# A change to a kernel

A Trainium2 kernel in raw Bass. Each change is traced through the code before it is run; then its result is given, and at the end why.

## The inputs

From the reference program:

~~~python
kernel_name = 'mk_prb_d1_jaxref_r4_50d9b7'
_drawn_inputs = setup_inputs
def setup_inputs(seed: int=0):
    np.random.seed(seed)
    _w = jnp.asarray
    def _L0_attn_setup():
        import jax, jax.numpy as jnp
        import numpy as np
        B, T, D = (8, 1024, 256)
        key = jax.random.key(seed)
        ks = jax.random.split(key, 7)
        s1 = 1.0 / np.sqrt(D)
        return {'x': jax.random.normal(ks[0], (B, T, D), dtype=jnp.float32), 'W1': jax.random.normal(ks[1], (D, D), dtype=jnp.float32) * s1, 'b1': jnp.zeros((D,), dtype=jnp.float32), 'w2': jax.random.normal(ks[2], (1, D), dtype=jnp.float32) * s1, 'b2': jnp.zeros((1,), dtype=jnp.float32), 'Wc': jax.random.normal(ks[3], (D, 2 * D), dtype=jnp.float32) * (1.0 / np.sqrt(2 * D)), 'bc': jnp.zeros((D,), dtype=jnp.float32)}
    _L0_attn_in = _L0_attn_setup()
    def _L0_ffn_setup():
        import jax, jax.numpy as jnp
        import numpy as np
        DIM = 256
        HIDDEN = 768
        SCALE = 1.0 / 127.0
        def _dequant(w_int, dtype):
            return w_int.astype(dtype) * jnp.asarray(SCALE, dtype)
        key = jax.random.key(seed)
        k_x, k_g, k_u, k_d = jax.random.split(key, 4)
        x = jax.random.normal(k_x, (4, 512, DIM), dtype=jnp.float32)
        w_gate = jax.random.randint(k_g, (HIDDEN, DIM), -127, 128, dtype=jnp.int32)
        w_up = jax.random.randint(k_u, (HIDDEN, DIM), -127, 128, dtype=jnp.int32)
        w_down = jax.random.randint(k_d, (DIM, HIDDEN), -127, 128, dtype=jnp.int32)
        return {'x': x, 'w_gate': w_gate, 'w_up': w_up, 'w_down': w_down}
    _L0_ffn_in = _L0_ffn_setup()
    _d = {'L0_attn_x': _L0_attn_in['x'], 'L0_attn_W1': _L0_attn_in['W1'], 'L0_attn_b1': _L0_attn_in['b1'], 'L0_attn_w2': _L0_attn_in['w2'], 'L0_attn_b2': _L0_attn_in['b2'], 'L0_attn_Wc': _L0_attn_in['Wc'], 'L0_attn_bc': _L0_attn_in['bc'], 'L0_ffn_w_gate': _L0_ffn_in['w_gate'], 'L0_ffn_w_up': _L0_ffn_in['w_up'], 'L0_ffn_w_down': _L0_ffn_in['w_down']}
    _x0 = _d['L0_attn_x']
    _d['L0_attn_x'] = jax.random.normal(jax.random.fold_in(jax.random.key(seed), 1), (2, 4096, 256), dtype=_x0.dtype)
    del _x0
    return _d
def setup_inputs(seed=0):
    import zlib
    import numpy as np
    out = dict(_drawn_inputs(seed))
    spreads = {'L0_attn_b1': (0.0, 0.1), 'L0_attn_bc': (0.0, 0.1)}
    factors = {}
    for name, (base, spread) in spreads.items():
        noise = np.random.default_rng([zlib.crc32(name.encode()), seed]).standard_normal(out[name].shape)
        drawn = base * np.exp(spread * noise) if base else spread * noise
        out[name] = jnp.asarray(drawn.astype(out[name].dtype))
    for name, factor in factors.items():
        out[name] = (out[name] * factor).astype(out[name].dtype)
    return out
~~~

## The kernel

This version passes the check below. Parts that the changes do not touch are left out, as marked.

~~~python
from contextlib import ExitStack
import numpy as np
import concourse.bass as bass
from concourse import mybir
F32 = mybir.dt.float32
F16 = mybir.dt.float16
BF16 = mybir.dt.bfloat16
I32 = mybir.dt.int32
ALU = mybir.AluOpType
ACT = mybir.ActivationFunctionType
AX = mybir.AxisListType
P = 128
SEQS, SEQ_LEN, D, HID = 2, 4096, 256, 768
TOKENS = SEQS * SEQ_LEN
BLK = 512
PAIR = 2 * P
NBLK = TOKENS // BLK
BLK_SEQ = SEQ_LEN // BLK
TILES = TOKENS // P
TILES_SEQ = SEQ_LEN // P
KD = D // P
KH = HID // P
EPS = 1e-5
INV127 = float(np.float32(1.0 / 127.0))
TINY = 1e-37
INT_LIMIT = 127.0
FLOAT_LIMIT = 8.0
X_UP = 1024.0
W_UP = 4096.0
WD_DOWN = 2.0 ** -6
BANKS = 8
SG_RING = 3
H_RING = 8
EX_RING = 3
SEED_AHEAD = 2.5
STAT_GROUPS = [[0], [1], [2], [3], [4, 5], [6, 7], [8, 9], [10, 11], [12, 13], [14, 15]]
TE, SE, VE, PO, SY = "TensorE", "ScalarE", "VectorE", "GpSimd", "SyncE"
STEP = {
# ... lines 39 to 54 left out
BRANCH_OF = {TE: "BrT", SE: "BrS", VE: "BrV", PO: "BrG", SY: "BrY"}
OPENS = {"Kp": "Kp", "Lb": "Lb", "Ss": "S", "Gg": "Gg", "Gu": "Gu", "Cs": "C", "M1": "M1", "M2": "M2", "M3": "M3"}
CLOSES = {"Kp": "Fl", "Lb": "Xl", "S": "Sv", "Gg": "Sg", "Gu": "Hl", "D": "Da", "M1": "V1", "M2": "V2", "M3": "V3"}
WHOLE = ("Gg", "Gu", "S", "C", "D")
LAST = NBLK - 1
BEGIN = {TE: 9.6, SE: 2.5, VE: 10.1, PO: 1.0, SY: 31.0}
SENT = {"Kg": 6.8, "Wgh": 6.8, "W1h": 8.2, "K1": 8.2, "Ku": 9.7, "Wuh": 9.7, "Kc": 11.8, "Wch": 11.8, "Wdh": 13.4,
        "Kd": 13.4, "Ke": 13.4}
ONCE = ("B", "R", "T")
AHEAD = ("Ln", "Lb", "Xh", "Xl", "Ss", "S", "Th", "Sv", "Gg", "Sg", "Gu", "H", "Hh", "Hl", "D")
def seeded(i, pr):
    return i >= NBLK - 2
def opened(st):
    kind, i, x = st
    if kind in OPENS:
        return OPENS[kind], i, x
    if (kind == "D" and not seeded(i, x)) or (kind == "Ct" and seeded(i, x)):
        return "D", i, x
    return None
def closing(group):
    kind, i, x = group
    if kind == "C":
        return ("Ct" if seeded(i, x) else "Ca"), i, x
    return CLOSES[kind], i, x
def closed_by(st):
    kind, i, x = st
    if kind in ("Ct", "Ca"):
        return ("C", i, x) if closing(("C", i, x)) == st else None
    for group, last in CLOSES.items():
        if last == kind:
            return group, i, x
    return None
def due_times():
# ... lines 88 to 91 left out
    for i in range(NBLK):
        after = KH * i + KH + 1 if i < LAST else NBLK * KH + 2
        place += [(after + 0.9, ("D", i, 0)), (after + 0.91, ("D", i, 1))]
        turn = 2.0 + 3.6 * (i - 1) if i else -1
        place += [(turn, ("Lb", i, 0)), (turn + 0.3, ("Lb", i, 1))]
        place += [(turn + 1.1, ("S", i, 0)), (turn + 1.5, ("S", i, 1))]
        if i % BLK_SEQ == BLK_SEQ - 1:
# ... lines 99 to 101 left out
    due, end, now = {}, {}, 0.0
    for _, st in sorted(place):
        due[st] = now
        now += STEP[st[0]][1]
        end[st] = now
    for g, blocks in enumerate(STAT_GROUPS):
        if g:
            first = due["Lb", blocks[0], 0]
            for n, i in enumerate(blocks):
                due["B", i, 0], due["B", i, 1] = first - 13.0 + 2.0 * n, first - 12.0 + 2.0 * n
            due["R", g, 0], due["T", g, 0] = first - 8.5, first - 8.4
    for i in range(NBLK):
        for pr in range(2):
# ... lines 115 to 133 left out
    for st, t in {"W1h": -3, "K1": 7, "W1l": -3, "Wgh": 2, "Wuh": -2, "Wdh": 3, "Kg": 7, "Kd": 9, "Ku": 8, "Kc": 9,
                  "Ke": 9, "Kf": 12, "Kp": 12, "Fl": 12, "Wch": 60, "Wcl": 61, "BrT": 12, "BrS": 12, "BrV": 12,
                  "BrG": 12, "BrY": 12}.items():
# ... lines 137 to 144 left out
DUE = due_times()
def needs(st, wide):
    kind, i, x = st
    m = KH * i + x
    if kind in ("W1h", "Wuh"):
        return []
    if kind in ("K1", "Ku", "Kc", "Ke"):
        return [(("Xl", 0, 1), 0)]
    if kind == "Kd":
        return [(("Kd", 0, 0) if x else ("Kg", 0, 1), 0)]
    if kind == "Kg":
        return [(("Kg", 0, 0), 0), (("Ss", 0, 1), 0)] if x else []
    follows = {"Wgh": ["W1h"], "Wch": ["Wgh"], "W1l": ["W1h"], "Wcl": ["W1l", "Wch"], "Wdh": ["Wuh"],
               "Kp": ["Kf"], "Fl": ["Kp"], "BrT": ["Fl"], "BrS": ["Fl"], "BrV": ["Fl"], "BrG": ["Fl", "Wdh"], "BrY": ["Fl"]}
    if kind in follows:
        return [((other, 0, 0), 0) for other in follows[kind]]
    if kind == "Kf":
        return [((other, 0, 0), 0) for other in ("K1", "Ku", "Kc", "Ke")] + [(("Kd", 0, 1), 0)]
    slot = [(("D", (m - H_RING) // KH, 1), 0)] if m >= H_RING + KH else []
# ... lines 164 to 187 left out
    if kind in ("Gg", "Gu"):
# ... lines 189 to 230 left out
class Plan:
    def __init__(self, wide, earlier=()):
        self.wide = wide
        self.earlier = {st[0]: 0 for st in DUE}
        once = [st for st in earlier if st[0] in ONCE or st[0] not in AHEAD]
        for st in earlier:
            self.earlier[st[0]] += st not in once
        self.place, self.before, self.held = {}, {}, dict.fromkeys(range(BANKS))
# ... lines 239 to 243 left out
        self.todo = {e: sorted((st for st in DUE if STEP[st[0]][0] == e and st not in skip), key=DUE.get)
                     for e in (TE, SE, VE, PO, SY)}
        self.order = []
        self.times = {0.0, *BEGIN.values(), *SENT.values(), *(15.0 + 1.6 * i for i in range(NBLK))}
        while any(self.todo.values()):
            now = min(self.times)
            self.times.remove(now)
# ... lines 251 to 255 left out
        for st in [*once, *self.order]:
            counts[st[0]] += 1
            self.count[st] = counts[st[0]]
    def early(self, e):
        mine = [st for st in self.order if STEP[st[0]][0] == e]
        return mine[:mine.index((BRANCH_OF[e], 0, 0))]
    def late(self, e):
        mine = [st for st in self.order if STEP[st[0]][0] == e]
        return mine if self.wide else mine[mine.index((BRANCH_OF[e], 0, 0)) + 1:]
    def ready(self, e, st):
        t = 13.4 + 1.6 * st[1] if st[0] == "B" else SENT.get(st[0], 0.0)
        if not self.wide and (BRANCH_OF[e], 0, 0) not in self.done and st[0] in STEP and not (
                st[0] in SENT or st[0] in ONCE or (st[0] in AHEAD and st[1] < (1 if st[0] in ("Hh", "Hl", "D") else 2)) or STEP[st[0]][0] != e
                or st[0] in ("W1l", "Kf", "Kp", "Fl", BRANCH_OF[e])):
            return None
        for need, into in needs(st, self.wide):
            if need not in self.done:
                return None
            by, when = self.done[need]
            t = max(t, when - into - (0.1 if by == e else 0.0))
        return t
    def ahead(self, st):
        sums = ("S" if st[0] == "Ss" else "C", *st[1:])
        total = 0.0
        for other in self.todo[TE]:
            if DUE[other] >= DUE[sums]:
                break
            total += STEP[other[0]][1]
        return total
    def bank_for(self, st, now):
        if st[0] == "Ct":
            return self.place["C", st[1], st[2]]
        if st[0] == "Kp":
            return BANKS - 1 if self.held[BANKS - 1] is None else None
        onto = st[0] in ("Ss", "Cs")
        keep = not self.wide and ("Kp", 0, 0) not in self.done
        ok = [n for n in range(BANKS - keep) if self.held[n] not in self.open_now and self.freed[n] <= now
              and (self.whole[n] or not onto)]
        return min(ok, key=lambda n: (self.whole[n], self.freed[n])) if ok else None
    def take_one(self, e, now):
        for st in self.todo[e][:80]:
            t = self.ready(e, st)
            if t is None or (t <= now and st[0] in ("Ss", "Cs") and self.ahead(st) > SEED_AHEAD):
                continue
            if t > now:
                self.times.add(t)
            elif opened(st) is None or self.bank_for(st, now) is not None:
                self.start(e, st, now)
                return
# ... lines 305 to 321 left out
FITS = Plan(False)
EARLY = [st for e in BEGIN for st in FITS.early(e)]
ANY = Plan(True, [st for st in EARLY if st in DUE])
def block_kernel(nc, x, w1, wc, wg, wu, wd, biases, w2b2_in, ident_in, tri_in, scratch, out):
    with ExitStack() as ctx:
        def sb(name, shape, dt):
            return ctx.enter_context(nc.sbuf_tensor(name, shape, dt))
        def sem(name):
            return ctx.enter_context(nc.semaphore(name))
        bank = [ctx.enter_context(nc.psum_tensor(f"bank{n}", [P, BLK], F32)) for n in range(BANKS)]
        xres = sb("xres", [P, TILES, D], F32)
# ... lines 333 to 335 left out
        WD_SHARE = KH * D // 2
        n_int, n_w1, n_wc = KH * D, KD * D, 2 * KD * D
        wide = sb("wide", [P, 3 * n_int + n_w1 + n_wc], F32)
        wg32, wu32, wd32 = (wide[:, n * n_int:(n + 1) * n_int] for n in range(3))
        w1_32 = wide[:, 3 * n_int:3 * n_int + n_w1].rearrange("p (k n) -> p k n", k=KD)
# ... lines 341 to 354 left out
        ident = sb("ident", [P, P], F32)
        tri = sb("tri", [P, P], F32)
        ones = sb("ones", [P, P], F32)
        w2b2 = sb("w2b2", [P, D + 1], F32)
        w2b, b2b = w2b2[:, 0:D], w2b2[:, D:D + 1]
        bias = sb("bias", [P, 2 * D], F32)
# ... lines 361 to 377 left out
        flag = sb("flag", [1, 1], I32)
        s_x0 = [sem(f"s_x0_{pr}") for pr in range(2)]
        s_x = [sem(f"s_x{i}") for i in range(NBLK)]
        s_w1, s_wc, s_wg, s_wu, s_wd, s_cst = map(sem, ("s_w1", "s_wc", "s_wg", "s_wu", "s_wd", "s_cst"))
        s_bias, s_ident, s_out, s_er = map(sem, ("s_bias", "s_ident", "s_out", "s_er"))
        s_rows = [sem(f"s_rows{n}") for n in range(2)]
        v_set, v_ok, v_flag, v_bn, v_mv, v_rs, v_rs0, v_xn, v_xlo, v_s, v_h, v_hlo, v_d, v_y, v_sc, v_m, v_w, v_k = map(
            sem, ("v_set", "v_ok", "v_flag", "v_bn", "v_mv", "v_rs", "v_rs0", "v_xn", "v_xlo", "v_s", "v_h", "v_hlo",
                  "v_d", "v_y", "v_sc", "v_m", "v_w", "v_k"))
        a_ok, a_xn, a_x, a_ss, a_s, a_sg, a_h, a_c, a_cs, a_y, a_e, a_w = map(
            sem, ("a_ok", "a_xn", "a_x", "a_ss", "a_s", "a_sg", "a_h", "a_c", "a_cs", "a_y", "a_e", "a_w"))
        p_ok, p_x, p_s, p_g, p_u, p_d, p_y, p_m = map(
            sem, ("p_ok", "p_x", "p_s", "p_g", "p_u", "p_d", "p_y", "p_m"))
        g_rs, g_x, g_ex, g_clo, g_w = map(sem, ("g_rs", "g_x", "g_ex", "g_clo", "g_w"))
        N_CONST = 2
        M_MAX, M_NEG, M_DEN, M_RECIP, M_T = 3, 4, 6, 10, 11
        M_STEPS = M_T
        NEWTON, SEED_STEPS = 3, 3
        ROOT_STEPS, ROOT_STEPS_DVE = 4 * NEWTON + 2, 3 * NEWTON
        MAGIC = float(0x5F3759DF)
        A_W, V_W, G_W = 3, 2, 2
        WARM = 25
        def half(t):
            return t.rearrange("p (a n) -> p a n", a=2)
        def tokens(i, pr):
            return slice(i * BLK + pr * PAIR, i * BLK + (pr + 1) * PAIR)
        def residual(i, pr):
            return xres[:, 4 * i + 2 * pr:4 * i + 2 * pr + 2, :].rearrange("p t d -> p (t d)")
        block = ctx.enter_context(nc.Block())
# ... lines 407 to 420 left out
            def nth(self, kind, i, x):
                return self.plan.count[kind, i, x]
            def xn(self, s, k, t):
                return xt32[:, k, t] if self.wide else xt16[:, s, k, t]
            def ctx(self, s, i, k, t):
                return ex[:, i % EX_RING, k, t] if self.wide else c16[:, i % 2, s, k, t]
            def w1(self, s, k):
                return w1_32[:, k, :] if self.wide else w1_16[:, s, k, :]
            def wc(self, s, k):
                return wc_32[:, k, :] if self.wide else wc_16[:, s, k, :]
            def up(self, which, k, j):
                w = (wg32, wu32) if self.wide else (wg16, wu16)
                return w[which][:, k * HID + j * P:k * HID + (j + 1) * P]
            def down(self, k):
                return (wd32 if self.wide else wd16)[:, k * D:(k + 1) * D]
            def h(self, s, n, t):
                if self.wide:
                    return hw[:, n % H_RING, t]
                return h_first[:, s, n, t] if n < KH else h16[:, s, (n - KH) % H_RING, t]
            def x_ready(self, i, pr):
                return (a_x, self.nth("Xh", i, pr)) if self.wide else (v_xlo, self.nth("Xl", i, pr))
            def h_ready(self, i, j):
                return (v_h, self.nth("H", i, j)) if self.wide else (v_hlo, self.nth("Hl", i, j))
            def ctx_ready(self, i, k):
                return (v_sc, self.nth("Sc", i, k)) if self.wide else (g_clo, self.nth("Cl", i, k))
# ... lines 446 to 464 left out
        def bank_of(pg, kind, i, n):
            return bank[pg.plan.place[kind, i, n]]
        def open_bank(eng, pg, kind, i, n):
            last = pg.plan.before[kind, i, n]
            if last is not None:
                eng.wait_ge(*pg.freed(last))
            return bank_of(pg, kind, i, n)
        def token_rows(a, i, pr=None):
            lo, n = (i * BLK, BLK) if pr is None else (tokens(i, pr).start, PAIR)
            return a[lo:lo + n, :].rearrange("(t p) d -> p t d", p=P)
        def turn(pe, pg, i, pr):
            b = bank_of(pg, "Lb", i, pr)
            pe.wait_ge(*((a_xn, pg.nth("Ln", i, pr)) if i or pg.wide else (v_xn, pr + 1)))
            for k in range(KD):
                for t in range(2):
                    mm = pe.transpose(b[:, (2 * k + t) * P:(2 * k + t + 1) * P],
                                      xnat[:, pr, t, k * P:(k + 1) * P], ident[:, :])
            mm.then_inc(p_x, 1)
        def tensor_step(pe, pg, kind, i, n):
            def onto(dst, lhs, rhs, stop):
                return pe.matmul(dst, lhs, rhs, start=False, stop=stop, skip_group_check=True)
            def scores(i, pr):
                b = bank_of(pg, "S", i, pr)
                if i == 0 and not pg.wide:
                    pe.wait_ge(v_w, 1)
                pe.wait_ge(a_ss, pg.nth("Ss", i, pr))
                pe.wait_ge(*pg.x_ready(i, pr))
                for t in range(2):
                    tok = slice(tokens(i, pr).start + t * P, tokens(i, pr).start + (t + 1) * P)
                    todo = [(k, s) for k in range(KD) for s in pg.passes]
                    for n, (k, (sx, sw)) in enumerate(todo):
                        mm = onto(b[:, t * D:(t + 1) * D], pg.xn(sx, k, tok), pg.w1(sw, k), n == len(todo) - 1)
                mm.then_inc(p_s, 1)
            def hidden(kind, i, j):
# ... lines 499 to 506 left out
                for n, (k, (sx, sw)) in enumerate(todo):
                    mm = pe.matmul(b[:, :], pg.up(which, k, j), pg.xn(sx, k, tok),
                                   start=n == 0, stop=n == len(todo) - 1)
                mm.then_inc(done, 1)
            def down(i, pr):
                if seeded(i, pr):
# ... lines 513 to 526 left out
                            mm = pe.matmul(dst, lhs, rhs, start=n == 0, stop=n == len(todo) - 1)
                        else:
                            mm = onto(dst, lhs, rhs, n == len(todo) - 1)
                mm.then_inc(p_d, 1)
            def combined(i, pr):
                b = bank_of(pg, "C", i, pr)
                if i == 0 and not pg.wide:
                    pe.wait_ge(v_w, V_W)
                pe.wait_ge(a_cs, pg.nth("Cs", i, pr))
                for t in range(2):
                    tok = slice(tokens(i, pr).start + t * P, tokens(i, pr).start + (t + 1) * P)
                    for k in range(KD):
                        for sx, sw in pg.passes:
                            onto(b[:, t * D:(t + 1) * D], pg.xn(sx, k, tok), pg.wc(sw, KD + k), False)
                for k in range(KD):
                    pe.wait_ge(*pg.ctx_ready(i, k))
                    for t in range(2):
                        blk = slice(pr * PAIR + t * P, pr * PAIR + (t + 1) * P)
                        for n, (sx, sw) in enumerate(pg.passes):
                            mm = onto(b[:, t * D:(t + 1) * D], pg.ctx(sx, i, k, blk), pg.wc(sw, k),
                                      k == KD - 1 and n == len(pg.passes) - 1)
                mm.then_inc(p_y, 1)
            if kind == "Lb":
                open_bank(pe, pg, kind, i, n)
# ... lines 551 to 559 left out
            elif kind == "Kp":
                pe.wait_ge(v_ok, 1)
                pe.matmul(bank_of(pg, "Kp", 0, 0)[:, 0:1], ones[:, :], guard[:, 8:9], start=True,
                          stop=True).then_inc(p_ok, 1)
            elif kind == "M1":
                b = open_bank(pe, pg, kind, i, n)
                pe.wait_ge(v_m, M_STEPS * i + M_MAX)
                pe.transpose(b[:, 0:P], mxb[:, :], ident[:, :]).then_inc(p_m, 1)
            elif kind == "M2":
                b = open_bank(pe, pg, kind, i, n)
                pe.wait_ge(a_e, i + 1)
                e = ee[:, i * TILES_SEQ:(i + 1) * TILES_SEQ]
                pe.matmul(b[:, 0:TILES_SEQ], tri[:, :], e, start=True, stop=True)
                pe.matmul(b[:, TILES_SEQ:2 * TILES_SEQ], ones[:, :], e,
                          start=True, stop=True).then_inc(p_m, 1)
            elif kind == "M3":
                b = open_bank(pe, pg, kind, i, n)
                pe.wait_ge(v_m, M_STEPS * i + M_RECIP)
                for q, t in enumerate((sm[:, 1, 0:TILES_SEQ], sm[:, 2, 0:TILES_SEQ])):
                    mm = pe.transpose(b[0:TILES_SEQ, q * P:(q + 1) * P], t, ident[:, :])
                mm.then_inc(p_m, 1)
        def tensor_program(pe, pg):
            if pg.wide:
                pe.wait_ge(a_sg, pg.plan.earlier["Sg"])
                pe.wait_ge(a_s, pg.plan.earlier["Th"])
                pe.wait_ge(a_h, pg.plan.earlier["Hh"])
                pe.wait_ge(v_hlo, pg.plan.earlier["Hl"])
                pe.wait_ge(v_s, pg.plan.earlier["Sv"])
                pe.wait_ge(v_h, pg.plan.earlier["H"])
                pe.wait_ge(v_xlo, pg.plan.earlier["Xl"])
                pe.wait_ge(a_w, A_W + 1)
                pe.wait_ge(v_w, V_W)
# ... lines 592 to 594 left out
        def bias_seed(act, pg, which, b, done):
            row = bias[:, which * D:(which + 1) * D].rearrange("p (t d) -> p t d", t=1)
            act.activation(half(b[:, :]), row.to_broadcast([P, 2, D]), ACT.Copy, scale=pg.sum_up).then_inc(done, 1)
        def scalar_step(act, pg, kind, i, n):
            if kind == "Ln":
                if i:
                    act.wait_ge(p_x, pg.nth("Lb", i - 1, n))
                    act.wait_ge(*root_ready(i))
                else:
                    act.wait_ge(v_w, V_W)
                for t in range(2):
                    c = 4 * i + 2 * n + t
# ... lines 607 to 609 left out
            elif kind == "Xh":
                act.wait_ge(p_x, pg.nth("Lb", i, n))
                dst = xt32[:, :, tokens(i, n)] if pg.wide else xt16[:, 0, :, tokens(i, n)]
                act.activation(dst, half(bank_of(pg, "Lb", i, n)[:, :]), ACT.Copy, scale=pg.x_up).then_inc(a_x, 1)
            elif kind == "Ss":
                if (i, n) == (0, 0):
                    act.wait_ge(s_bias, 16)
                bias_seed(act, pg, 0, open_bank(act, pg, "S", i, n), a_ss)
            elif kind == "Th":
                b = bank_of(pg, "S", i, n)
                act.wait_ge(p_s, pg.nth("S", i, n))
                act.activation(b[:, :], b[:, :], ACT.Tanh, scale=1.0 / pg.sum_up).then_inc(a_s, 1)
            elif kind == "Sg":
                m = KH * i + n
                if m >= SG_RING:
                    act.wait_ge(v_h, pg.nth("H", *divmod(m - SG_RING, KH)))
                act.wait_ge(p_g, pg.nth("Gg", i, n))
                act.activation(sg[:, m % SG_RING, :], bank_of(pg, "Gg", i, n)[:, :], ACT.Silu,
                               scale=pg.silu_scale).then_inc(a_sg, 1)
            elif kind == "Hh" and not pg.wide:
                m = KH * i + n
                if m >= KH + H_RING:
                    act.wait_ge(p_d, pg.nth("D", (m - H_RING) // KH, 1))
                act.wait_ge(v_h, pg.nth("H", i, n))
                act.activation(pg.h(0, m, slice(0, BLK)), bank_of(pg, "Gu", i, n)[:, :], ACT.Copy).then_inc(a_h, 1)
            elif kind == "Cs":
                bias_seed(act, pg, 1, open_bank(act, pg, "C", i, n), a_cs)
            elif kind == "Ct":
                b = bank_of(pg, "C", i, n)
                act.wait_ge(p_y, pg.nth("C", i, n))
                act.activation(b[:, :], b[:, :], ACT.Tanh, scale=1.0 / pg.sum_up).then_inc(a_y, 1)
            elif kind == "Ch" and not pg.wide:
                if i >= 2:
                    act.wait_ge(p_y, pg.nth("C", i - 2, 1))
                else:
                    act.wait_ge(v_w, V_W)
                act.wait_ge(v_sc, pg.nth("Sc", i, n))
                act.activation(pg.ctx(0, i, n, slice(0, BLK)), ex[:, i % EX_RING, n, :], ACT.Copy).then_inc(a_c, 1)
            elif kind == "W1h":
                act.wait_ge(s_w1, 16)
                act.activation(w1_16[:, 0, :, :], w1_32, ACT.Copy, scale=W_UP).then_inc(a_w, 1)
            elif kind == "Wgh":
                act.wait_ge(s_wg, 16)
                act.activation(wg16, wg32.bitcast(I32), ACT.Copy).then_inc(a_w, 1)
            elif kind == "Wch":
                act.wait_ge(s_wc, 16)
                act.activation(wc_16[:, 0, :, :], wc_32, ACT.Copy, scale=W_UP).then_inc(a_w, 1)
            elif kind in ("Kg", "Kd"):
# ... lines 658 to 669 left out
        def scalar_program(act, pg):
            if pg.wide:
                act.wait_ge(p_x, pg.plan.earlier["Lb"])
                act.wait_ge(p_u, pg.plan.earlier["Gu"])
                act.wait_ge(p_d, pg.plan.earlier["D"])
                act.activation(wg32, wg32.bitcast(I32), ACT.Copy, scale=INV127).then_inc(a_w, 1)
            for kind, i, n in pg.plan.late(SE):
                scalar_step(act, pg, kind, i, n)
        def check_reduce(eng, n, w, axis):
            return eng.tensor_reduce(guard[:, n:n + 1], w, axis, ALU.max, apply_absolute_value=True)
        def vector_stats(dve, i, pr):
            done = 2 * i + pr
            dve.wait_ge(s_x[i] if i else s_x0[pr], 16)
            if done >= 2:
                dve.wait_ge(v_mv, done - 1)
            for t in range(2 * pr, 2 * pr + 2):
                ins = dve.bn_stats(stats[:, t, :], xres[:, 4 * i + t, :])
            ins.then_inc(v_bn, 1)
            dve.wait_ge(v_bn, done + 1)
            for t in range(2 * pr, 2 * pr + 2):
                ins = dve.bn_aggr(mv[:, 4 * i + t, :], stats[:, t, :])
            ins.then_inc(v_mv, 1)
        def columns(g):
            return slice(4 * STAT_GROUPS[g][0], 4 * STAT_GROUPS[g][-1] + 4)
        def root_seed(dve, g):
            t, n = columns(g), [SEED_STEPS * g]
            def step(ins):
                n[0] += 1
                ins.then_inc(v_rs, 1)
                dve.wait_ge(v_rs, n[0])
            dve.wait_ge(v_mv, 2 * STAT_GROUPS[g][-1] + 2)
            step(dve.tensor_scalar(veps[:, t], mv[:, t, 1], EPS, None, ALU.add))
            dve.tensor_scalar(minus_half[:, t], veps[:, t], -0.5, None, ALU.mult)
            step(dve.tensor_scalar(seed[:, t], veps[:, t].bitcast(I32), 1, None, ALU.logical_shift_right))
            step(dve.tensor_scalar(rstd[:, t].bitcast(I32), seed[:, t], -1.0, MAGIC, ALU.mult, ALU.add))
        def root_newton(eng, s, g, done):
            t, n = columns(g), [done]
            def step(ins):
                n[0] += 1
                ins.then_inc(s, 1)
                eng.wait_ge(s, n[0])
# ... lines 711 to 723 left out
        def root_ready(i):
            g = next(g for g, blocks in enumerate(STAT_GROUPS) if i in blocks)
            return g_rs, ROOT_STEPS * g
        def normalise_first(dve, pr):
            dve.wait_ge(v_rs0, ROOT_STEPS_DVE)
            for t in range(2):
                c = 2 * pr + t
                ins = dve.tensor_scalar(xnat[:, pr, t, :], xres[:, c, :], mv[:, c, 0:1], rstd[:, c:c + 1],
                                        ALU.subtract, ALU.mult)
            ins.then_inc(v_xn, 1)
        def vector_step(dve, pg, kind, i, n):
            def softmax_start(q):
                def step(ins, n):
                    ins.then_inc(v_m, 1)
                    dve.wait_ge(v_m, M_STEPS * q + n)
                dve.wait_ge(v_s, max(pg.nth("Sv", b, pr) for b in range(BLK_SEQ * q, BLK_SEQ * (q + 1))
                                     for pr in range(2)))
                if q:
                    dve.wait_ge(a_e, q)
                step(dve.tensor_scalar(sm[:, 0, 0:TILES_SEQ], score[:, q * TILES_SEQ:(q + 1) * TILES_SEQ],
                                       b2b, None, ALU.add), 1)
                step(dve.tensor_reduce(sm[:, 3, 0:1], sm[:, 0, 0:TILES_SEQ], AX.X, ALU.max), 2)
                step(dve.tensor_copy(mxb[:, :], sm[:, 3, 0:1].to_broadcast([P, P])), 3)
            def softmax_max(q):
                dve.wait_ge(p_m, 3 * q + 1)
                dve.tensor_reduce(sm[:, 3, 1:2], bank_of(pg, "M1", q, 0)[:, 0:P], AX.X, ALU.max,
                                  negate=True).then_inc(v_m, 1)
            def softmax_shares(q):
                n = [M_STEPS * q + M_NEG]
                def step(ins):
                    n[0] += 1
                    ins.then_inc(v_m, 1)
                    dve.wait_ge(v_m, n[0])
# ... lines 757 to 769 left out
            def softmax_rows(q):
                dve.wait_ge(p_m, 3 * q + 3)
                if q:
                    dve.wait_ge(s_er, 16 * q)
                dve.tensor_copy(erT[:, :, :], half(bank_of(pg, "M3", q, 0)[0:TILES_SEQ, 0:2 * P])).then_inc(v_m, 1)
            if kind == "B":
                vector_stats(dve, i, n)
            elif kind == "R":
                root_seed(dve, i)
            elif kind == "Xl" and not pg.wide:
                dve.wait_ge(a_x, pg.nth("Xh", i, n))
                dve.scalar_tensor_tensor(out=xt16[:, 1, :, tokens(i, n)], in0=half(bank_of(pg, "Lb", i, n)[:, :]),
                                         scalar=X_UP, in1=xt16[:, 0, :, tokens(i, n)],
                                         op0=ALU.mult, op1=ALU.subtract).then_inc(v_xlo, 1)
            elif kind == "Sv":
                if (i, n) == (0, 0):
                    dve.wait_ge(s_cst, 16 * N_CONST)
                dve.wait_ge(a_s, pg.nth("Th", i, n))
                for t in range(2):
                    c = 4 * i + 2 * n + t
                    h = bank_of(pg, "S", i, n)[:, t * D:(t + 1) * D]
                    ins = dve.tensor_tensor_reduce(h, h, w2b, 1.0, 0.0, ALU.mult, ALU.add,
                                                   score[:, c:c + 1])
                ins.then_inc(v_s, 1)
            elif kind == "H":
                m = KH * i + n
                b = bank_of(pg, "Gu", i, n)
                if pg.wide:
# ... lines 798 to 800 left out
                    if m >= H_RING:
                        dve.wait_ge(p_d, pg.nth("D", (m - H_RING) // KH, 1))
                dst = pg.h(0, m, slice(0, BLK)) if pg.wide else b[:, :]
                dve.wait_ge(a_sg, pg.nth("Sg", i, n))
                dve.wait_ge(p_u, pg.nth("Gu", i, n))
                dve.scalar_tensor_tensor(out=dst, in0=b[:, :], scalar=pg.up_scale, in1=sg[:, m % SG_RING, :],
                                         op0=ALU.mult, op1=ALU.mult).then_inc(v_h, 1)
            elif kind == "Hl" and not pg.wide:
                m = KH * i + n
                dve.wait_ge(a_h, pg.nth("Hh", i, n))
                dve.tensor_tensor(pg.h(1, m, slice(0, BLK)), bank_of(pg, "Gu", i, n)[:, :],
                                  pg.h(0, m, slice(0, BLK)), ALU.subtract).then_inc(v_hlo, 1)
            elif kind == "Da":
                dve.wait_ge(p_d, pg.nth("D", i, n))
                dve.tensor_tensor(residual(i, n), bank_of(pg, "D", i, n)[:, :], residual(i, n),
                                  ALU.add).then_inc(v_d, 1)
            elif kind == "Ca":
                dve.wait_ge(a_y, pg.nth("Ct", i, n))
                dve.wait_ge(v_d, pg.nth("Da", i, n))
                dve.tensor_tensor(residual(i, n), bank_of(pg, "C", i, n)[:, :], residual(i, n),
                                  ALU.add).then_inc(v_y, 1)
            elif kind == "Sc":
                first = i % BLK_SEQ == 0
                dve.wait_ge(g_ex, pg.nth("N", i, n))
                dve.wait_ge(s_rows[i % 2], 16 * (i // 2 + 1))
                if not first:
                    dve.wait_ge(v_sc, pg.nth("Sc", i - 1, n))
                t = ex[:, i % EX_RING, n, :]
                dve.tensor_tensor_scan(t, rows[:, i % 2, 1, :], t,
                                       0.0 if first else ex[:, (i - 1) % EX_RING, n, BLK - 1:BLK],
                                       ALU.mult, ALU.add).then_inc(v_sc, 1)
            elif kind == "W1l":
                dve.wait_ge(a_w, 1)
                dve.scalar_tensor_tensor(out=w1_16[:, 1, :, :], in0=w1_32, scalar=W_UP, in1=w1_16[:, 0, :, :],
                                         op0=ALU.mult, op1=ALU.subtract).then_inc(v_w, 1)
            elif kind == "Wcl":
                dve.wait_ge(a_w, A_W)
# ... lines 838 to 871 left out
        def vector_program(dve, pg):
            if pg.wide:
                dve.wait_ge(g_w, 1)
                dve.wait_ge(p_x, pg.plan.earlier["Lb"])
                dve.wait_ge(p_u, pg.plan.earlier["Gu"])
                dve.wait_ge(p_d, pg.plan.earlier["D"])
                dve.tensor_tensor(shift[:, 0:4], mv[:, 0:4, 0], rstd[:, 0:4], ALU.mult).then_inc(v_rs0, 1)
                dve.wait_ge(v_rs0, ROOT_STEPS_DVE + 1)
                dve.tensor_scalar(shift[:, 0:4], shift[:, 0:4], -1.0, None, ALU.mult)
                dve.tensor_scalar(wu32, wu32.bitcast(I32), INV127, None, ALU.mult).then_inc(v_w, 1)
            for kind, i, n in pg.plan.late(VE):
                vector_step(dve, pg, kind, i, n)
        def pool_step(pool, pg, kind, i, k):
# ... lines 885 to 912 left out
            elif kind == "Cl" and not pg.wide:
                pool.wait_ge(a_c, pg.nth("Ch", i, k))
                pool.tensor_tensor(pg.ctx(1, i, k, slice(0, BLK)), ex[:, i % EX_RING, k, :],
                                   pg.ctx(0, i, k, slice(0, BLK)), ALU.subtract).then_inc(g_clo, 1)
        def pool_program(pool, pg):
            if pg.wide:
                pool.tensor_scalar(wd32, wd32.bitcast(I32), INV127, 0.0, ALU.mult, ALU.add).then_inc(g_w, 1)
            for kind, i, k in pg.plan.late(PO):
                pool_step(pool, pg, kind, i, k)
        def sync_step(sp, pg, kind, i, n):
            if kind == "Er":
                sp.wait_ge(v_m, M_STEPS * i + M_T)
                sp.dma_start(scratch[i].rearrange("q (t p) -> t q p", p=P), erT[:, :, :]).then_inc(s_er, 16)
            elif kind == "Ro":
                seq, first = i // BLK_SEQ, i % BLK_SEQ * BLK
                sp.wait_ge(s_er, 16 * (seq + 1))
                if i >= 2:
                    sp.wait_ge(g_ex, pg.nth("N", i - 2, KD - 1))
                    sp.wait_ge(v_sc, pg.nth("Sc", i - 2, KD - 1))
                sp.dma_start(rows[:, i % 2, :, :], scratch[seq][:, first:first + BLK].partition_broadcast(P)) \
                    .then_inc(s_rows[i % 2], 16)
            elif kind == "O":
                sp.wait_ge(v_d, pg.nth("Da", i, n))
                if not seeded(i, n):
                    sp.wait_ge(v_y, pg.nth("Ca", i, n))
                sp.dma_start(token_rows(out, i, n),
                             xres[:, 4 * i + 2 * n:4 * i + 2 * n + 2, :]).then_inc(s_out, 16)
        def sync_program(sp, pg):
            for kind, i, n in pg.plan.late(SY):
                sync_step(sp, pg, kind, i, n)
            sp.wait_ge(s_out, 16 * 2 * NBLK)
        def branch(eng, program, who):
            eng.wait_ge(v_flag, 1)
            narrow_ok = who.value_load(flag[0:1, 0:1], min_val=0, max_val=1)
            with who.If(narrow_ok == 1):
                program(eng, Program(False))
            with who.Else():
                program(eng, Program(True))
        @block.sync
        def _(sp):
            def load_x(i):
                sp.dma_start(xres[:, 4 * i:4 * i + 4, :], token_rows(x, i)).then_inc(s_x[i], 16)
            def halves(w):
                return w.rearrange("(k p) n -> p k n", p=P)
            for pr in range(2):
                sp.dma_start(xres[:, 2 * pr:2 * pr + 2, :], token_rows(x, 0, pr)).then_inc(s_x0[pr], 16)
            sp.dma_start(half(wg32.bitcast(I32)), halves(wg)).then_inc(s_wg, 16)
            sp.dma_start(ident[:, :], ident_in).then_inc(s_ident, 16)
            sp.dma_start(w1_32, halves(w1)).then_inc(s_w1, 16)
            sp.dma_start(half(wu32.bitcast(I32)), halves(wu)).then_inc(s_wu, 16)
            sp.dma_start(bias[:, :], biases.partition_broadcast(P)).then_inc(s_bias, 16)
            sp.dma_start(wc_32, halves(wc)).then_inc(s_wc, 16)
            sp.dma_start(wd32.bitcast(I32).rearrange("p (k n) -> p k n", k=KH), halves(wd)).then_inc(s_wd, 16)
            sp.dma_start(w2b2[:, :], w2b2_in.partition_broadcast(P)).then_inc(s_cst, 16)
            load_x(1)
            sp.dma_start(tri[:, :], tri_in).then_inc(s_cst, 16)
            for i in range(2, NBLK):
                load_x(i)
            branch(sp, sync_program, nc.sync)
        warm = sg[:, 0, :].bitcast(F16)
        fits = Program(False)
        @block.scalar
        def _(act):
            act.wait_ge(v_set, 1)
            act.activation(spare[:, SEQS:], one[:, :], ACT.Silu)
            for kind, i, n in FITS.early(SE):
                scalar_step(act, fits, kind, i, n)
            branch(act, scalar_program, nc.scalar)
        @block.tensor
        def _(pe):
            pe.wait_ge(v_set, 2)
            for n in range(WARM):
                pe.matmul(bank[n % BANKS][:, :], warm[:, 0:P], warm[:, 0:BLK], start=True, stop=True)
            pe.wait_ge(s_ident, 16)
            for kind, i, n in FITS.early(TE):
                tensor_step(pe, fits, kind, i, n)
            branch(pe, tensor_program, nc.tensor)
        @block.gpsimd
        def _(pool):
            for kind, i, k in FITS.early(PO):
                pool_step(pool, fits, kind, i, k)
            branch(pool, pool_program, nc.gpsimd)
        @block.vector
        def _(dve):
            dve.memset(limit[:, :], -INT_LIMIT)
            dve.memset(one[:, :], 1.0).then_inc(v_set, 1)
            dve.memset(warm[:, 0:BLK], 1.0).then_inc(v_set, 1)
            dve.memset(ones[:, :], 1.0).then_inc(v_set, 1)
            for pr in range(2):
                vector_stats(dve, 0, pr)
            root_seed(dve, 0)
            root_newton(dve, v_rs0, 0, 0)
            for pr in range(2):
                normalise_first(dve, pr)
            for kind, i, n in FITS.early(VE):
                vector_step(dve, fits, kind, i, n)
            branch(dve, vector_program, nc.vector)
def kernel(**inputs):
# ... lines 1011 to 1027 left out
    args = [nc.dram_tensor("in_" + name, v.shape, mybir.dt.from_np(v.dtype), kind="ExternalInput").ap()
            for name, v in arrays.items()]
    out = nc.dram_tensor("out_y", (TOKENS, D), F32, kind="ExternalOutput").ap()
    scratch = nc.dram_tensor("scratch", (SEQS, 2, SEQ_LEN), F32, kind="Internal").ap()
# ... lines 1032 to 1035 left out
~~~

## The check

Each version is built for the chip and then run in the instruction-level simulator with its race detector on. The run must end, and the outputs must be finite and agree with the reference within bounds. A version can fail by a data race, a semaphore race, a deadlock, NaN or inf, wrong values, a read of memory that it has not written, or a refusal by the build. The simulator fills memory that was never written with NaN and refuses most reads of bytes that still belong to an earlier tile. The race detector takes semaphore waits and drains, with what follows from them, as order. Queue order serves between TensorE's matmuls and transposes, except in the row-tile case below; on another engine it does not order a compute instruction's write after an earlier compute instruction's read, whatever the distance. It also counts as data races, when nothing orders them, two engines on one PSUM bank and 32-partition quadrant, reads included; two matmuls from different row tiles of one tiling mode into one bank and quadrant; and two Pool instructions in which different Q7 cores both read or both write the same 16 partitions, the cores being counted from each operand's start partition. A wait on an engine's compute instruction covers its earlier compute instructions. Most reads of SBUF or PSUM bytes last written under another tensor's name are refused, padding included.

## Change 1, to the kernel above

~~~diff
--- before.py
+++ after.py
@@ -57,9 +57,9 @@
 CLOSES = {"Kp": "Fl", "Lb": "Xl", "S": "Sv", "Gg": "Sg", "Gu": "Hl", "D": "Da", "M1": "V1", "M2": "V2", "M3": "V3"}
 WHOLE = ("Gg", "Gu", "S", "C", "D")
 LAST = NBLK - 1
-BEGIN = {TE: 9.6, SE: 2.5, VE: 10.1, PO: 1.0, SY: 31.0}
-SENT = {"Kg": 6.8, "Wgh": 6.8, "W1h": 8.2, "K1": 8.2, "Ku": 9.7, "Wuh": 9.7, "Kc": 11.8, "Wch": 11.8, "Wdh": 13.4,
-        "Kd": 13.4, "Ke": 13.4}
+BEGIN = {TE: 9.1, SE: 2.5, VE: 9.9, PO: 1.0, SY: 33.0}
+SENT = {"W1h": 6.2, "K1": 6.2, "Kg": 8.8, "Wgh": 8.8, "Ku": 11.2, "Wuh": 11.2, "Sv": 11.7, "Kd": 15.4, "Ke": 15.4,
+        "Wdh": 15.4, "Kc": 18.6, "Wch": 18.6}
 ONCE = ("B", "R", "T")
 AHEAD = ("Ln", "Lb", "Xh", "Xl", "Ss", "S", "Th", "Sv", "Gg", "Sg", "Gu", "H", "Hh", "Hl", "D")
 def seeded(i, pr):
@@ -92,7 +92,7 @@
     for i in range(NBLK):
         after = KH * i + KH + 1 if i < LAST else NBLK * KH + 2
         place += [(after + 0.9, ("D", i, 0)), (after + 0.91, ("D", i, 1))]
-        turn = 2.0 + 3.6 * (i - 1) if i else -1
+        turn = 2.5 + 3.55 * (i - 1) if i else -1
         place += [(turn, ("Lb", i, 0)), (turn + 0.3, ("Lb", i, 1))]
         place += [(turn + 1.1, ("S", i, 0)), (turn + 1.5, ("S", i, 1))]
         if i % BLK_SEQ == BLK_SEQ - 1:
@@ -108,7 +108,7 @@
         if g:
             first = due["Lb", blocks[0], 0]
             for n, i in enumerate(blocks):
-                due["B", i, 0], due["B", i, 1] = first - 13.0 + 2.0 * n, first - 12.0 + 2.0 * n
+                due["B", i, 0], due["B", i, 1] = first - 10.0 + 2.0 * n, first - 9.0 + 2.0 * n
             due["R", g, 0], due["T", g, 0] = first - 8.5, first - 8.4
     for i in range(NBLK):
         for pr in range(2):
@@ -153,11 +153,11 @@
     if kind == "Kd":
         return [(("Kd", 0, 0) if x else ("Kg", 0, 1), 0)]
     if kind == "Kg":
-        return [(("Kg", 0, 0), 0), (("Ss", 0, 1), 0)] if x else []
-    follows = {"Wgh": ["W1h"], "Wch": ["Wgh"], "W1l": ["W1h"], "Wcl": ["W1l", "Wch"], "Wdh": ["Wuh"],
+        return [(("Kg", 0, 0) if x else ("Wgh", 0, 0), 0)]
+    follows = {"Wgh": ["W1h", "Xh1"], "Wch": ["Wgh"], "W1l": ["W1h"], "Wcl": ["W1l", "Wch"], "Wdh": ["Wuh"],
                "Kp": ["Kf"], "Fl": ["Kp"], "BrT": ["Fl"], "BrS": ["Fl"], "BrV": ["Fl"], "BrG": ["Fl", "Wdh"], "BrY": ["Fl"]}
     if kind in follows:
-        return [((other, 0, 0), 0) for other in follows[kind]]
+        return [(("Xh", 0, 1) if other == "Xh1" else (other, 0, 0), 0) for other in follows[kind]]
     if kind == "Kf":
         return [((other, 0, 0), 0) for other in ("K1", "Ku", "Kc", "Ke")] + [(("Kd", 0, 1), 0)]
     slot = [(("D", (m - H_RING) // KH, 1), 0)] if m >= H_RING + KH else []
@@ -244,7 +244,7 @@
         self.todo = {e: sorted((st for st in DUE if STEP[st[0]][0] == e and st not in skip), key=DUE.get)
                      for e in (TE, SE, VE, PO, SY)}
         self.order = []
-        self.times = {0.0, *BEGIN.values(), *SENT.values(), *(15.0 + 1.6 * i for i in range(NBLK))}
+        self.times = {0.0, *BEGIN.values(), *SENT.values(), 9.2, 9.9}
         while any(self.todo.values()):
             now = min(self.times)
             self.times.remove(now)
@@ -263,9 +263,9 @@
         mine = [st for st in self.order if STEP[st[0]][0] == e]
         return mine if self.wide else mine[mine.index((BRANCH_OF[e], 0, 0)) + 1:]
     def ready(self, e, st):
-        t = 13.4 + 1.6 * st[1] if st[0] == "B" else SENT.get(st[0], 0.0)
+        t = 12.0 + (1.4 if st[1] == 1 else 2.6 * st[1]) if st[0] == "B" else SENT.get(st[0], 0.0)
         if not self.wide and (BRANCH_OF[e], 0, 0) not in self.done and st[0] in STEP and not (
-                st[0] in SENT or st[0] in ONCE or (st[0] in AHEAD and st[1] < (1 if st[0] in ("Hh", "Hl", "D") else 2)) or STEP[st[0]][0] != e
+                (st[0] in SENT and st[1] < 2) or st[0] in ONCE or (st[0] in AHEAD and st[1] < (1 if st[0] in ("Hh", "Hl", "D") else 2)) or STEP[st[0]][0] != e
                 or st[0] in ("W1l", "Kf", "Kp", "Fl", BRANCH_OF[e])):
             return None
         for need, into in needs(st, self.wide):
@@ -378,25 +378,24 @@
         flag = sb("flag", [1, 1], I32)
         s_x0 = [sem(f"s_x0_{pr}") for pr in range(2)]
         s_x = [sem(f"s_x{i}") for i in range(NBLK)]
-        s_w1, s_wc, s_wg, s_wu, s_wd, s_cst = map(sem, ("s_w1", "s_wc", "s_wg", "s_wu", "s_wd", "s_cst"))
-        s_bias, s_ident, s_out, s_er = map(sem, ("s_bias", "s_ident", "s_out", "s_er"))
+        s_w1, s_wc, s_wg, s_wu, s_wd, s_w2, s_tri = map(sem, ("s_w1", "s_wc", "s_wg", "s_wu", "s_wd", "s_w2", "s_tri"))
+        s_b1, s_bc, s_ident, s_out, s_er = map(sem, ("s_b1", "s_bc", "s_ident", "s_out", "s_er"))
         s_rows = [sem(f"s_rows{n}") for n in range(2)]
-        v_set, v_ok, v_flag, v_bn, v_mv, v_rs, v_rs0, v_xn, v_xlo, v_s, v_h, v_hlo, v_d, v_y, v_sc, v_m, v_w, v_k = map(
+        v_set, v_ok, v_flag, v_bn, v_mv, v_rs, v_rs0, v_xn, v_xlo, v_s, v_h, v_hlo, v_d, v_y, v_sc, v_m, v_w, v_k, v_half = map(
             sem, ("v_set", "v_ok", "v_flag", "v_bn", "v_mv", "v_rs", "v_rs0", "v_xn", "v_xlo", "v_s", "v_h", "v_hlo",
-                  "v_d", "v_y", "v_sc", "v_m", "v_w", "v_k"))
+                  "v_d", "v_y", "v_sc", "v_m", "v_w", "v_k", "v_half"))
         a_ok, a_xn, a_x, a_ss, a_s, a_sg, a_h, a_c, a_cs, a_y, a_e, a_w = map(
             sem, ("a_ok", "a_xn", "a_x", "a_ss", "a_s", "a_sg", "a_h", "a_c", "a_cs", "a_y", "a_e", "a_w"))
-        p_ok, p_x, p_s, p_g, p_u, p_d, p_y, p_m = map(
-            sem, ("p_ok", "p_x", "p_s", "p_g", "p_u", "p_d", "p_y", "p_m"))
+        p_warm, p_ok, p_x, p_s, p_g, p_u, p_d, p_half, p_y, p_m = map(
+            sem, ("p_warm", "p_ok", "p_x", "p_s", "p_g", "p_u", "p_d", "p_half", "p_y", "p_m"))
         g_rs, g_x, g_ex, g_clo, g_w = map(sem, ("g_rs", "g_x", "g_ex", "g_clo", "g_w"))
-        N_CONST = 2
         M_MAX, M_NEG, M_DEN, M_RECIP, M_T = 3, 4, 6, 10, 11
         M_STEPS = M_T
         NEWTON, SEED_STEPS = 3, 3
         ROOT_STEPS, ROOT_STEPS_DVE = 4 * NEWTON + 2, 3 * NEWTON
         MAGIC = float(0x5F3759DF)
         A_W, V_W, G_W = 3, 2, 2
-        WARM = 25
+        WARM = 22
         def half(t):
             return t.rearrange("p (a n) -> p a n", a=2)
         def tokens(i, pr):
@@ -527,6 +526,8 @@
                             mm = pe.matmul(dst, lhs, rhs, start=n == 0, stop=n == len(todo) - 1)
                         else:
                             mm = onto(dst, lhs, rhs, n == len(todo) - 1)
+                    if (i, pr, t) == (LAST, 1, 0):
+                        mm.then_inc(p_half, 1)
                 mm.then_inc(p_d, 1)
             def combined(i, pr):
                 b = bank_of(pg, "C", i, pr)
@@ -568,6 +569,7 @@
             elif kind == "M2":
                 b = open_bank(pe, pg, kind, i, n)
                 pe.wait_ge(a_e, i + 1)
+                pe.wait_ge(s_tri, 16)
                 e = ee[:, i * TILES_SEQ:(i + 1) * TILES_SEQ]
                 pe.matmul(b[:, 0:TILES_SEQ], tri[:, :], e, start=True, stop=True)
                 pe.matmul(b[:, TILES_SEQ:2 * TILES_SEQ], ones[:, :], e,
@@ -612,8 +614,8 @@
                 dst = xt32[:, :, tokens(i, n)] if pg.wide else xt16[:, 0, :, tokens(i, n)]
                 act.activation(dst, half(bank_of(pg, "Lb", i, n)[:, :]), ACT.Copy, scale=pg.x_up).then_inc(a_x, 1)
             elif kind == "Ss":
-                if (i, n) == (0, 0):
-                    act.wait_ge(s_bias, 16)
+                act.wait_ge(s_b1, 16)
+                act.wait_ge(p_warm, 1)
                 bias_seed(act, pg, 0, open_bank(act, pg, "S", i, n), a_ss)
             elif kind == "Th":
                 b = bank_of(pg, "S", i, n)
@@ -633,6 +635,7 @@
                 act.wait_ge(v_h, pg.nth("H", i, n))
                 act.activation(pg.h(0, m, slice(0, BLK)), bank_of(pg, "Gu", i, n)[:, :], ACT.Copy).then_inc(a_h, 1)
             elif kind == "Cs":
+                act.wait_ge(s_bc, 16)
                 bias_seed(act, pg, 1, open_bank(act, pg, "C", i, n), a_cs)
             elif kind == "Ct":
                 b = bank_of(pg, "C", i, n)
@@ -783,7 +786,7 @@
                                          op0=ALU.mult, op1=ALU.subtract).then_inc(v_xlo, 1)
             elif kind == "Sv":
                 if (i, n) == (0, 0):
-                    dve.wait_ge(s_cst, 16 * N_CONST)
+                    dve.wait_ge(s_w2, 16)
                 dve.wait_ge(a_s, pg.nth("Th", i, n))
                 for t in range(2):
                     c = 4 * i + 2 * n + t
@@ -811,9 +814,13 @@
                 dve.tensor_tensor(pg.h(1, m, slice(0, BLK)), bank_of(pg, "Gu", i, n)[:, :],
                                   pg.h(0, m, slice(0, BLK)), ALU.subtract).then_inc(v_hlo, 1)
             elif kind == "Da":
+                b, to = bank_of(pg, "D", i, n), residual(i, n)
+                if (i, n) == (LAST, 1):
+                    dve.wait_ge(p_half, 1)
+                    dve.tensor_tensor(to[:, 0:D], b[:, 0:D], to[:, 0:D], ALU.add).then_inc(v_half, 1)
+                    b, to = b[:, D:], to[:, D:]
                 dve.wait_ge(p_d, pg.nth("D", i, n))
-                dve.tensor_tensor(residual(i, n), bank_of(pg, "D", i, n)[:, :], residual(i, n),
-                                  ALU.add).then_inc(v_d, 1)
+                dve.tensor_tensor(to, b[:, :], to, ALU.add).then_inc(v_d, 1)
             elif kind == "Ca":
                 dve.wait_ge(a_y, pg.nth("Ct", i, n))
                 dve.wait_ge(v_d, pg.nth("Da", i, n))
@@ -931,6 +938,12 @@
                     sp.wait_ge(v_sc, pg.nth("Sc", i - 2, KD - 1))
                 sp.dma_start(rows[:, i % 2, :, :], scratch[seq][:, first:first + BLK].partition_broadcast(P)) \
                     .then_inc(s_rows[i % 2], 16)
+            elif (kind, i, n) == ("O", LAST, 1):
+                last = token_rows(out, i, n)
+                sp.wait_ge(v_half, 1)
+                sp.dma_start(last[:, 0:1, :], xres[:, TILES - 2:TILES - 1, :]).then_inc(s_out, 16)
+                sp.wait_ge(v_d, pg.nth("Da", i, n))
+                sp.dma_start(last[:, 1:2, :], xres[:, TILES - 1:TILES, :]).then_inc(s_out, 16)
             elif kind == "O":
                 sp.wait_ge(v_d, pg.nth("Da", i, n))
                 if not seeded(i, n):
@@ -940,7 +953,7 @@
         def sync_program(sp, pg):
             for kind, i, n in pg.plan.late(SY):
                 sync_step(sp, pg, kind, i, n)
-            sp.wait_ge(s_out, 16 * 2 * NBLK)
+            sp.wait_ge(s_out, 16 * (2 * NBLK + 1))
         def branch(eng, program, who):
             eng.wait_ge(v_flag, 1)
             narrow_ok = who.value_load(flag[0:1, 0:1], min_val=0, max_val=1)
@@ -956,17 +969,19 @@
                 return w.rearrange("(k p) n -> p k n", p=P)
             for pr in range(2):
                 sp.dma_start(xres[:, 2 * pr:2 * pr + 2, :], token_rows(x, 0, pr)).then_inc(s_x0[pr], 16)
+            sp.dma_start(w1_32, halves(w1)).then_inc(s_w1, 16)
+            sp.dma_start(ident[:, :], ident_in).then_inc(s_ident, 16)
+            sp.dma_start(bias[:, 0:D], biases[0:D].partition_broadcast(P)).then_inc(s_b1, 16)
             sp.dma_start(half(wg32.bitcast(I32)), halves(wg)).then_inc(s_wg, 16)
-            sp.dma_start(ident[:, :], ident_in).then_inc(s_ident, 16)
-            sp.dma_start(w1_32, halves(w1)).then_inc(s_w1, 16)
             sp.dma_start(half(wu32.bitcast(I32)), halves(wu)).then_inc(s_wu, 16)
-            sp.dma_start(bias[:, :], biases.partition_broadcast(P)).then_inc(s_bias, 16)
+            sp.dma_start(w2b2[:, :], w2b2_in.partition_broadcast(P)).then_inc(s_w2, 16)
+            load_x(1)
+            sp.dma_start(wd32.bitcast(I32).rearrange("p (k n) -> p k n", k=KH), halves(wd)).then_inc(s_wd, 16)
+            load_x(2)
             sp.dma_start(wc_32, halves(wc)).then_inc(s_wc, 16)
-            sp.dma_start(wd32.bitcast(I32).rearrange("p (k n) -> p k n", k=KH), halves(wd)).then_inc(s_wd, 16)
-            sp.dma_start(w2b2[:, :], w2b2_in.partition_broadcast(P)).then_inc(s_cst, 16)
-            load_x(1)
-            sp.dma_start(tri[:, :], tri_in).then_inc(s_cst, 16)
-            for i in range(2, NBLK):
+            sp.dma_start(bias[:, D:], biases[D:2 * D].partition_broadcast(P)).then_inc(s_bc, 16)
+            sp.dma_start(tri[:, :], tri_in).then_inc(s_tri, 16)
+            for i in range(3, NBLK):
                 load_x(i)
             branch(sp, sync_program, nc.sync)
         warm = sg[:, 0, :].bitcast(F16)
@@ -982,7 +997,8 @@
         def _(pe):
             pe.wait_ge(v_set, 2)
             for n in range(WARM):
-                pe.matmul(bank[n % BANKS][:, :], warm[:, 0:P], warm[:, 0:BLK], start=True, stop=True)
+                mm = pe.matmul(bank[n % BANKS][:, :], warm[:, 0:P], warm[:, 0:BLK], start=True, stop=True)
+            mm.then_inc(p_warm, 1)
             pe.wait_ge(s_ident, 16)
             for kind, i, n in FITS.early(TE):
                 tensor_step(pe, fits, kind, i, n)
~~~

### Trace

1. The diff, hunk by hunk.
- `BEGIN`, `SENT`: new planner times; "Sv" joins `SENT`.
- `due_times`: new `turn` and `due["B"]` constants.
- `needs`: "Kg" 0 follows "Wgh", "Kg" 1 no longer follows ("Ss",0,1); "Wgh" follows "W1h" and ("Xh",0,1).
- `Plan.__init__`: `self.times` drops the per-block times and gains 9.2 and 9.9.
- `ready`: new "B" times; `SENT` steps are early only for `st[1] < 2`.
- Semaphores: `s_cst` becomes `s_w2` and `s_tri`; `s_bias` becomes `s_b1` and `s_bc`; `v_half`, `p_warm`, `p_half` are new. `N_CONST` goes; `WARM` is 22.
- `down`: `p_half` is incremented at `(i, pr, t) == (LAST, 1, 0)`.
- "M2": waits on `s_tri`.
- "Ss": waits on `s_b1` and `p_warm`.
- "Cs": waits on `s_bc`.
- "Sv": waits on `s_w2`.
- "Da": for (15,1), split into two adds on the "D" bank and `xres`.
- "O": for (15,1), split into two DMAs on `s_out`.
- `sync_program`: final count `16 * (2 * NBLK + 1)`.
- Loads: reordered; `bias` arrives in two DMAs.
- Warm-up: the last matmul increments `p_warm`.

2. `down` for (15,1). `LAST` is 15 and `seeded(15, 1)` is true, since 15 >= 14. The loop body of `down` is partly left out. The printed lines show the added `if` one level outside the `n` loop, so it runs inside the `t` loop once the group for `t == 0` has been issued. `mm.then_inc(p_d, 1)` sits outside both loops and attaches to the last matmul of `t == 1`. The two increments land on different instructions. `p_half` reaches 1 when the last `t == 0` matmul completes. For every other (i, pr), such as (0,0) or (7,1), nothing changes.

3. Where do the `t == 1` matmuls write? "Da" reads `bank_of(pg, "D", i, n)` as one `[P, BLK]` fp32 tensor, that is 512 values, 2 KiB per partition, one bank. It is added to `residual(i, n)`, which holds two token tiles of 256 columns. Tile `t == 0` therefore occupies columns 0:256 and tile `t == 1` columns 256:512 of the same bank, both on all 128 partitions, all four quadrants. The new code confirms the split with `b[:, 0:D]` and `b[:, D:]`.

4. The new first add. VectorE runs `dve.wait_ge(p_half, 1)` and then `dve.tensor_tensor(to[:, 0:D], b[:, 0:D], to[:, 0:D], ALU.add)`. This reads PSUM columns 0:256. Is it ordered against the `t == 1` matmuls? `p_half` orders it after the `t == 0` matmuls only. The wait that covers `t == 1`, `dve.wait_ge(p_d, pg.nth("D", i, n))`, comes after this instruction. In the other direction, `v_half` is awaited only by `sp.wait_ge(v_half, 1)`; the diff adds no TensorE wait on it.

5. Could an earlier VectorE wait already cover the whole group? That would need a wait that covers the last matmul of ("D",15,1). In `due_times`, `after = NBLK * KH + 2` for `LAST`, so ("D",15,0) and ("D",15,1) are placed at 98.9 and 98.91, beyond the block's other placements in the printed lines. Because (15,1) is seeded, `opened` makes "Ct" open the "D" group on the "C" bank, so ("C",15,1) and ("Ct",15,1) precede it. The preceding ("Da",15,0) waits on `p_d` for ("D",15,0) only. No printed VectorE wait reaches past the `t == 0` group. The Trainium skill, page "PSUM — Partial Sum Buffer", states that two engines on one bank and quadrant collide even at disjoint columns, a TensorE write against a VectorE read included. The check counts such a pair as a data race. The read of columns 0:256 and the writes to 256:512 are unordered on every schedule. Both `Program(False)` and `Program(True)` emit this "Da", so the branch taken does not matter.

6. The second add. `b, to = b[:, D:], to[:, D:]` gives two `[128, 256]` views, and `b[:, :]` re-slices one whole. It has one PSUM input and waits on `p_d`. It touches `xres` tile 63, while its neighbour touches tile 62, so the two do not overlap in SBUF.

7. The split "O". `residual(15, 1)` is `xres[:, 62:64, :]`, and `TILES - 2` is 62. `last` has shape `[128, 2, 256]`; `last[:, 0:1, :]` matches `xres[:, 62:63, :]`. The first DMA waits on `v_half`, the second on `v_d`. No `v_y` wait is needed, as the generic branch skips it for seeded pairs. The count is 31 ordinary stores plus 2, which is 33 × 16 = 528 = `16 * (2 * NBLK + 1)`. Only the full total is awaited.

8. The split load semaphores. Each of `s_b1`, `s_bc`, `s_w2`, `s_tri` has one DMA and is awaited at 16. `bias_seed` with `which` 0 reads `bias[:, 0:256]` behind `s_b1`; with `which` 1 it reads `bias[:, 256:512]` behind `s_bc`. The old `s_cst` wait at ("Sv",0,0) also covered `tri` indirectly; "M2" now waits on `s_tri` itself. `w2b` is read behind `s_w2` at (0,0), and `b2b` later on the same engine in `softmax_start`. `biases[0:D]` presumes a one-dimensional tensor; `kernel` is left out. `load_x` covers 1, 2, then 3 to 15, with block 0 loaded through `s_x0`.

9. The warm-up. With 22 matmuls, `n % 8` writes banks 0 to 5 three times and banks 6 and 7 twice, each over all 512 columns, so every written-bit is set for the seeded groups. The Trainium skill, page "TensorE: Matmul & The Clock Gate", states that matmuls complete in program order, so `p_warm` on the last one covers all 22. An "Ss" seed that the planner now places before ("Xh",0,0) is ordered by `act.wait_ge(p_warm, 1)`.

10. Counted waits on `a_w`. `W1l` waits for `a_w` 1, meaning "W1h"; "Wgh" still follows "W1h" and "Wch" follows "Wgh", so the values 1, 2, 3 keep their meaning. Does "Wgh" after ("Xh",0,1) form a cycle? "Xh" waits on `p_x`, which waits on `v_xn` and `s_ident`; none of these printed waits needs `a_w`.

11. The planner. `start`, the loop in `__init__`, `freed`, parts of `needs` and the "Kg"/"Kd" bodies are left out, so the new order and bank assignment cannot be formed. If those lines add no end times, a shorter `self.times` could run out; `take_one` does add `t` for steps not yet ready. A race from the new order, for instance "Kg" 1 without ("Ss",0,1), can be neither shown nor excluded from the printed lines.

12. Weighing. The load, count and warm-up changes close on printed waits. An earlier fault from the replanned order is possible but unshown. The fault of steps 4 and 5 is certain on every schedule: the VectorE read of `b[:, 0:D]` behind `p_half` shares a bank and all quadrants with the `t == 1` matmuls of ("D",15,1), with no order between them. The forecast is a PSUM bank conflict reported as a data race near the end of the run.

Verdict before the run: it fails with a data race (chance of passing: 4 in 100).

### Result

The version failed with a data race.

~~~text
PsumBankConflict: PSUM bank conflict (core 0): DVE READ(bank3) and the earlier PE WRITE(bank3) both use PSUM bank 3, partitions 0-31, and nothing orders them: the earlier instruction is PE instruction #2849 and engine DVE is only synchronized with PE instructions through #2837.
Prior Instruction I-6042 :  PE Matmult out=[dt.float32@bank3_set+256:[[512, 128], [1, 256]]] in=[dt.float16@narrow_set+4352:[[8192, 128], [1, 256]], dt.float16@wide_set+4992:[[12288, 128], [1, 128]]] start_tensor_calc=False stop_tensor_calc=True tile_size=(128, 128) tile_position=(0, 0)  update:S[p_d]++1
Current Instruction I-10266 : DVE TensorTensor wait:S[p_half]>=1 out=[dt.float32@xres_set+15872:[[16384, 128], [1, 256]]] in=[dt.float32@bank3_set:[[512, 128], [1, 256]], dt.float32@xres_set+15872:[[16384, 128], [1, 256]]] op=AluOpType.add  update:S[v_half]++1
~~~

## Trying a fix

Steps 4 and 5 found it: I-10266 adds `xres` tile 62 (offset 15872) behind `p_half`, covering PE through #2837; I-6042, #2849, writes `bank3` from column 256 and alone raises `p_d`. Both adds need the `p_d` wait first; `p_half` then has no use.

~~~diff
--- before.py
+++ after.py
@@ -387,6 +387,6 @@
         a_ok, a_xn, a_x, a_ss, a_s, a_sg, a_h, a_c, a_cs, a_y, a_e, a_w = map(
             sem, ("a_ok", "a_xn", "a_x", "a_ss", "a_s", "a_sg", "a_h", "a_c", "a_cs", "a_y", "a_e", "a_w"))
-        p_warm, p_ok, p_x, p_s, p_g, p_u, p_d, p_half, p_y, p_m = map(
-            sem, ("p_warm", "p_ok", "p_x", "p_s", "p_g", "p_u", "p_d", "p_half", "p_y", "p_m"))
+        p_warm, p_ok, p_x, p_s, p_g, p_u, p_d, p_y, p_m = map(
+            sem, ("p_warm", "p_ok", "p_x", "p_s", "p_g", "p_u", "p_d", "p_y", "p_m"))
         g_rs, g_x, g_ex, g_clo, g_w = map(sem, ("g_rs", "g_x", "g_ex", "g_clo", "g_w"))
         M_MAX, M_NEG, M_DEN, M_RECIP, M_T = 3, 4, 6, 10, 11
@@ -527,6 +527,4 @@
                         else:
                             mm = onto(dst, lhs, rhs, n == len(todo) - 1)
-                    if (i, pr, t) == (LAST, 1, 0):
-                        mm.then_inc(p_half, 1)
                 mm.then_inc(p_d, 1)
             def combined(i, pr):
@@ -816,9 +814,8 @@
             elif kind == "Da":
                 b, to = bank_of(pg, "D", i, n), residual(i, n)
+                dve.wait_ge(p_d, pg.nth("D", i, n))
                 if (i, n) == (LAST, 1):
-                    dve.wait_ge(p_half, 1)
                     dve.tensor_tensor(to[:, 0:D], b[:, 0:D], to[:, 0:D], ALU.add).then_inc(v_half, 1)
                     b, to = b[:, D:], to[:, D:]
-                dve.wait_ge(p_d, pg.nth("D", i, n))
                 dve.tensor_tensor(to, b[:, :], to, ALU.add).then_inc(v_d, 1)
             elif kind == "Ca":
~~~

The `p_d` wait covers the last matmul of ("D", 15, 1) and its earlier ones, so neither add meets a TensorE write in the bank. `v_half` still releases the first store before the second add, the add halves stay disjoint, and `s_out` still reaches 528. No wait on `p_half` remains. The main risk is a later fault hidden behind the stop, but little work follows ("Da", 15, 1), so passing is likely. Chance of passing: 92 in 100.

The patched version passed the check.

The pass confirms that moving the `p_d` wait ahead of the first add removes the conflict; the patched version was not run on a chip. It cures the fault and gives up the overlap of that add with the `t == 1` matmuls, keeping the two adds and the split store. "alone raises `p_d`" is too strong: `mm.then_inc(p_d, 1)` ends every "D" step. Removing the `p_half` increment and name was not tested alone.

## Why change 1 failed

The rule is that two engines may not use one bank and 32-partition quadrant unordered, even at disjoint columns. It comes from the check and the Trainium skill, page "PSUM — Partial Sum Buffer". Before the change, the wait on `p_d` ahead of the single add protected this read.

A chip can be harmed too, when the read and a matmul access the bank at the same time: that page reports a collision error and mostly wrong data for colliding reads (not run for this kernel).

The trace in hindsight. Steps 4 and 5 decided it. Steps 2 and 3 inferred the `t` loop and the column layout from partly left-out lines of `down`; `bank3_set+256` on the matmul that raises `p_d` confirms the layout. Step 5 relied on partly left-out placements; the message confirms that no VectorE wait reached past #2837. Step 8 presumed the shape of `biases`, and step 11 left the replanned order open, including "Kg" 1 without ("Ss",0,1). The patched version leaves both as the change made them and passes, so they hold in the simulator on the branch that the run took. No second fault was claimed, and none showed.

To carry over. When a change lets VectorE or ScalarE start reading part of a PSUM result early, check whether the remaining matmuls write the same bank and quadrant. Disjoint columns give no protection, so the read and those matmuls must be ordered: the reader waits for the last of them, or TensorE waits for the read before it issues them. Otherwise the parts must lie in different banks or quadrants.
